# Moving one more embedding table (feature 2) from row gathers to the one-hot matmul lookup, with the group, ring and schedule sizes adapted to 15 gathered and 11 looked-up features

A Trainium2 kernel in raw Bass, reviewed for correctness before it was run.

## The reference

~~~python
import numpy as np
import jax
import jax.numpy as jnp
def _softmax(x, axis=-1):
    return jax.nn.softmax(x, axis=axis)
def _gelu(x):
    return jax.nn.gelu(x, approximate=True)
def _silu(x):
    return jax.nn.silu(x)
def _sigmoid(x):
    return jax.nn.sigmoid(x)
def _layernorm(x, axis=-1, eps=1e-05):
    m = jnp.mean(x, axis=axis, keepdims=True)
    v = jnp.var(x, axis=axis, keepdims=True)
    return (x - m) / jnp.sqrt(v + eps)
def _scatter_add(tgt, idx, src, axis=0):
    return tgt.at[idx].add(src)
def _segment_sum(src, seg, n):
    return jax.ops.segment_sum(src, seg, n)
kernel_name = 'mk_dlrm_tower_d1_rec_r8_8f63c8'
def setup_inputs(seed: int=0):
    np.random.seed(seed)
    _w = jnp.asarray
    def _rec_inputs():
        import jax
        import jax.numpy as jnp
        _tk = jax.random.key(seed)
        ids = jnp.stack([jax.random.randint(jax.random.fold_in(_tk, 200 + f), (2048,), 0, v, jnp.int32) for f, v in enumerate([1250, 1000, 1250, 12500, 1250, 1000, 125000, 1000, 1250, 1000, 12500, 1250, 1250, 1250, 1250, 1250, 1250, 1000, 1250, 1250, 1000, 1250, 1000, 12500, 1000, 1000])], axis=1)
        tbl_0 = 0.05 * jax.random.normal(jax.random.fold_in(_tk, 500 + 0), (1250, 128), jnp.float32)
        tbl_1 = 0.05 * jax.random.normal(jax.random.fold_in(_tk, 500 + 1), (1000, 128), jnp.float32)
        tbl_2 = 0.05 * jax.random.normal(jax.random.fold_in(_tk, 500 + 2), (1250, 128), jnp.float32)
        tbl_3 = 0.05 * jax.random.normal(jax.random.fold_in(_tk, 500 + 3), (12500, 128), jnp.float32)
        tbl_4 = 0.05 * jax.random.normal(jax.random.fold_in(_tk, 500 + 4), (1250, 128), jnp.float32)
        tbl_5 = 0.05 * jax.random.normal(jax.random.fold_in(_tk, 500 + 5), (1000, 128), jnp.float32)
        tbl_6 = 0.05 * jax.random.normal(jax.random.fold_in(_tk, 500 + 6), (125000, 128), jnp.float32)
        tbl_7 = 0.05 * jax.random.normal(jax.random.fold_in(_tk, 500 + 7), (1000, 128), jnp.float32)
        tbl_8 = 0.05 * jax.random.normal(jax.random.fold_in(_tk, 500 + 8), (1250, 128), jnp.float32)
        tbl_9 = 0.05 * jax.random.normal(jax.random.fold_in(_tk, 500 + 9), (1000, 128), jnp.float32)
        tbl_10 = 0.05 * jax.random.normal(jax.random.fold_in(_tk, 500 + 10), (12500, 128), jnp.float32)
        tbl_11 = 0.05 * jax.random.normal(jax.random.fold_in(_tk, 500 + 11), (1250, 128), jnp.float32)
        tbl_12 = 0.05 * jax.random.normal(jax.random.fold_in(_tk, 500 + 12), (1250, 128), jnp.float32)
        tbl_13 = 0.05 * jax.random.normal(jax.random.fold_in(_tk, 500 + 13), (1250, 128), jnp.float32)
        tbl_14 = 0.05 * jax.random.normal(jax.random.fold_in(_tk, 500 + 14), (1250, 128), jnp.float32)
        tbl_15 = 0.05 * jax.random.normal(jax.random.fold_in(_tk, 500 + 15), (1250, 128), jnp.float32)
        tbl_16 = 0.05 * jax.random.normal(jax.random.fold_in(_tk, 500 + 16), (1250, 128), jnp.float32)
        tbl_17 = 0.05 * jax.random.normal(jax.random.fold_in(_tk, 500 + 17), (1000, 128), jnp.float32)
        tbl_18 = 0.05 * jax.random.normal(jax.random.fold_in(_tk, 500 + 18), (1250, 128), jnp.float32)
        tbl_19 = 0.05 * jax.random.normal(jax.random.fold_in(_tk, 500 + 19), (1250, 128), jnp.float32)
        tbl_20 = 0.05 * jax.random.normal(jax.random.fold_in(_tk, 500 + 20), (1000, 128), jnp.float32)
        tbl_21 = 0.05 * jax.random.normal(jax.random.fold_in(_tk, 500 + 21), (1250, 128), jnp.float32)
        tbl_22 = 0.05 * jax.random.normal(jax.random.fold_in(_tk, 500 + 22), (1000, 128), jnp.float32)
        tbl_23 = 0.05 * jax.random.normal(jax.random.fold_in(_tk, 500 + 23), (12500, 128), jnp.float32)
        tbl_24 = 0.05 * jax.random.normal(jax.random.fold_in(_tk, 500 + 24), (1000, 128), jnp.float32)
        tbl_25 = 0.05 * jax.random.normal(jax.random.fold_in(_tk, 500 + 25), (1000, 128), jnp.float32)
        _rk = jax.random.fold_in(_tk, 7)
        r_dense_features = -0.000520686 + 1.00062 * jax.random.normal(jax.random.fold_in(_rk, 101), (2048, 128), jnp.float32)
        W_top1 = 0.0405887 * jax.random.normal(jax.random.fold_in(_tk, 801), (607, 512), jnp.float32)
        W_top2 = 0.0441942 * jax.random.normal(jax.random.fold_in(_tk, 802), (512, 256), jnp.float32)
        W_top3 = 0.0625 * jax.random.normal(jax.random.fold_in(_tk, 803), (256, 1), jnp.float32)
        b_top1 = jnp.zeros((512,), jnp.float32)
        b_top2 = jnp.zeros((256,), jnp.float32)
        return (r_dense_features, ids, tbl_0, tbl_1, tbl_2, tbl_3, tbl_4, tbl_5, tbl_6, tbl_7, tbl_8, tbl_9, tbl_10, tbl_11, tbl_12, tbl_13, tbl_14, tbl_15, tbl_16, tbl_17, tbl_18, tbl_19, tbl_20, tbl_21, tbl_22, tbl_23, tbl_24, tbl_25, W_top1, b_top1, W_top2, b_top2, W_top3)
    r_dense_features, ids, tbl_0, tbl_1, tbl_2, tbl_3, tbl_4, tbl_5, tbl_6, tbl_7, tbl_8, tbl_9, tbl_10, tbl_11, tbl_12, tbl_13, tbl_14, tbl_15, tbl_16, tbl_17, tbl_18, tbl_19, tbl_20, tbl_21, tbl_22, tbl_23, tbl_24, tbl_25, W_top1, b_top1, W_top2, b_top2, W_top3 = _rec_inputs()
    def _L0_rec_setup():
        import jax, jax.numpy as jnp
        import numpy as np
        F = 26
        B, D = (2048, 128)
        _IU0, _IU1 = np.triu_indices(F + 1, k=1)
        _IU0 = jnp.asarray(_IU0)
        _IU1 = jnp.asarray(_IU1)
        key = jax.random.key(seed)
        k1, k2 = jax.random.split(key)
        dense_features = jax.random.normal(k1, (B, D), dtype=jnp.float32)
        sparse_features = jax.random.normal(k2, (B, F, D), dtype=jnp.float32)
        return {'dense_features': dense_features, 'sparse_features': sparse_features}
    _L0_rec_all = _L0_rec_setup()
    _L0_rec_in = {k: v for k, v in _L0_rec_all.items() if k in ()}
    del _L0_rec_all
    return {'r_dense_features': r_dense_features, 'ids': ids, 'tbl_0': tbl_0, 'tbl_1': tbl_1, 'tbl_2': tbl_2, 'tbl_3': tbl_3, 'tbl_4': tbl_4, 'tbl_5': tbl_5, 'tbl_6': tbl_6, 'tbl_7': tbl_7, 'tbl_8': tbl_8, 'tbl_9': tbl_9, 'tbl_10': tbl_10, 'tbl_11': tbl_11, 'tbl_12': tbl_12, 'tbl_13': tbl_13, 'tbl_14': tbl_14, 'tbl_15': tbl_15, 'tbl_16': tbl_16, 'tbl_17': tbl_17, 'tbl_18': tbl_18, 'tbl_19': tbl_19, 'tbl_20': tbl_20, 'tbl_21': tbl_21, 'tbl_22': tbl_22, 'tbl_23': tbl_23, 'tbl_24': tbl_24, 'tbl_25': tbl_25, 'W_top1': W_top1, 'b_top1': b_top1, 'W_top2': W_top2, 'b_top2': b_top2, 'W_top3': W_top3}
def reference(r_dense_features, ids, tbl_0, tbl_1, tbl_2, tbl_3, tbl_4, tbl_5, tbl_6, tbl_7, tbl_8, tbl_9, tbl_10, tbl_11, tbl_12, tbl_13, tbl_14, tbl_15, tbl_16, tbl_17, tbl_18, tbl_19, tbl_20, tbl_21, tbl_22, tbl_23, tbl_24, tbl_25, W_top1, b_top1, W_top2, b_top2, W_top3):
    import jax
    import jax.numpy as jnp
    def _L0_rec_ref(dense_features, sparse_features):
        import jax, jax.numpy as jnp
        import numpy as np
        F = 26
        B, D = (2048, 128)
        _IU0, _IU1 = np.triu_indices(F + 1, k=1)
        _IU0 = jnp.asarray(_IU0)
        _IU1 = jnp.asarray(_IU1)
        combined = jnp.concatenate([dense_features[:, None, :], sparse_features], axis=1)
        interactions = jnp.einsum('bfd,bgd->bfg', combined, combined)
        interactions_flat = interactions[:, _IU0, _IU1]
        return jnp.concatenate([dense_features, interactions_flat], axis=1)
    e = jnp.stack([tbl_0[ids[:, 0]], tbl_1[ids[:, 1]], tbl_2[ids[:, 2]], tbl_3[ids[:, 3]], tbl_4[ids[:, 4]], tbl_5[ids[:, 5]], tbl_6[ids[:, 6]], tbl_7[ids[:, 7]], tbl_8[ids[:, 8]], tbl_9[ids[:, 9]], tbl_10[ids[:, 10]], tbl_11[ids[:, 11]], tbl_12[ids[:, 12]], tbl_13[ids[:, 13]], tbl_14[ids[:, 14]], tbl_15[ids[:, 15]], tbl_16[ids[:, 16]], tbl_17[ids[:, 17]], tbl_18[ids[:, 18]], tbl_19[ids[:, 19]], tbl_20[ids[:, 20]], tbl_21[ids[:, 21]], tbl_22[ids[:, 22]], tbl_23[ids[:, 23]], tbl_24[ids[:, 24]], tbl_25[ids[:, 25]]], axis=1)
    z = _L0_rec_ref(r_dense_features, e)
    z = z.reshape(z.shape[0], -1)
    h = jnp.concatenate([z, r_dense_features], axis=1)
    h = jnp.maximum(h @ W_top1 + b_top1, 0.0)
    h = jnp.maximum(h @ W_top2 + b_top2, 0.0)
    y = h @ W_top3
    return y
_drawn_inputs = setup_inputs
def setup_inputs(seed=0):
    import zlib
    import numpy as np
    out = dict(_drawn_inputs(seed))
    spreads = {'b_top1': (0.0, 0.1), 'b_top2': (0.0, 0.1)}
    factors = {}
    for name, (base, spread) in spreads.items():
        noise = np.random.default_rng([zlib.crc32(name.encode()), seed]).standard_normal(out[name].shape)
        drawn = base * np.exp(spread * noise) if base else spread * noise
        out[name] = jnp.asarray(drawn.astype(out[name].dtype))
    for name, factor in factors.items():
        out[name] = (out[name] * factor).astype(out[name].dtype)
    return out
~~~

## The kernel before

This version passed the check below.

~~~python
from contextlib import ExitStack
import numpy as np
import concourse.bass as bass
from concourse import mybir
F32, F32R, I32 = mybir.dt.float32, mybir.dt.float32r, mybir.dt.int32
ALU = mybir.AluOpType
RELU = mybir.ActivationFunctionType.Relu
P = 128
BATCH, D, FEATURES = 2048, 128, 26
TILES = BATCH // P
PER_BLOCK = 4
BLOCKS = TILES // PER_BLOCK
LAST = BLOCKS - 1
COLS = PER_BLOCK * P
PER_HALF = 2
HALF_COLS = PER_HALF * P
VECTORS = FEATURES + 1
REACH = (VECTORS - 1) // 2
PAIRS = VECTORS * REACH
H1, H2 = 512, 256
LAYER1, LAYER2 = H1 // P, H2 // P
LOOKED_UP = {0: 1250, 1: 1000, 5: 1000, 7: 1000, 9: 1000, 17: 1000, 20: 1000, 22: 1000, 24: 1000, 25: 1000}
LOOK_FEATURES = list(LOOKED_UP)
ROW_FEATURES = [f for f in range(FEATURES) if f not in LOOKED_UP]
N_ROW, N_LOOK = len(ROW_FEATURES), len(LOOK_FEATURES)
LOOKS = BLOCKS * N_LOOK
SLOT_VECTORS = [0] + [f + 1 for f in ROW_FEATURES] + [f + 1 for f in LOOK_FEATURES]
LOOK_SLOT = 1 + N_ROW
ROWS_K = 125
ROWS_SPRAY = ROWS_K - ROWS_K % 16
CHUNKS = [LOOKED_UP[f] // ROWS_K for f in LOOK_FEATURES]
TABLE_PLACES = 4
HOT_PLACES = 20
ID_PLACES = 3
LOOK_PLACES = 15
SPLIT_AHEAD = 2
HIGH, LOW = range(2)
IN_GROUP = 4
N_GROUPS = N_ROW // IN_GROUP
IN_QUAD = 4
QUADS = P // IN_QUAD
AT_ONCE = 2
SQUARE = AT_ONCE * VECTORS
HALF_P = P // AT_ONCE
SPAN = P // IN_QUAD
LOADED = VECTORS + SPAN
PER_BANK = 8
FILLS = QUADS // PER_BANK
WRAPPED = VECTORS + REACH
F_PER_K = P // REACH
K_PAIRS = F_PER_K * REACH
K_TILES = 1 + PAIRS // K_PAIRS
PAIR_SLICES = K_TILES - 1
STORES = 2 * IN_QUAD
PAIR_LOADS = PAIR_SLICES * IN_QUAD
WEIGHT_LOADS = 7
SHORT_BANKS, LOOK_BANKS, OUT_BANKS = N_GROUPS, 2, 2
UNITS = [(m, 0, COLS) for m in range(LAST)] + [(LAST, 0, HALF_COLS), (LAST, HALF_COLS, HALF_COLS + P),
                                               (LAST, HALF_COLS + P, COLS)]
STORED = [(t, PER_HALF) for t in range(0, TILES - PER_HALF, PER_HALF)] + [(TILES - 2, 1), (TILES - 1, 1)]
OUTS = LAYER1 + LAYER2 + 1
FIRST, SECOND, THIRD = range(LAYER1), range(LAYER1, LAYER1 + LAYER2), LAYER1 + LAYER2
HALVES_AFTER = [6, 5, 5, 4]
FIRST_MOVES = [(0, 8), (8, N_LOOK)]
LOOKS_BEFORE_TURN = 4
def halves(s):
    c = CHUNKS[s % N_LOOK]
    return [range(c // 2), range(c // 2, c)]
def chunks_before(s):
    return s // N_LOOK * sum(CHUNKS) + sum(CHUNKS[:s % N_LOOK])
HALF_ENDS = [chunks_before(s) + part[-1] + 1 for s in range(LOOKS) for part in halves(s)]
def look_steps(half):
    s, h = divmod(half, 2)
    part = list(halves(s)[h])
    return [("look", s, part[:2]), ("look", s, part[2:])]
def out_steps(v):
    return ([("product", v, i, k) for i in FIRST for k in range(K_TILES)]
            + [("product", v, i, k) for i in SECOND for k in range(LAYER1)] + [("third", v)])
def matmuls(step):
    return 2 * len(step[2]) if step[0] == "look" else 2
def merge(looks, outs, spread):
    at = [(spread * (i + 0.5) / len(looks), 0, i) for i in range(len(looks))]
    at += [((i + 0.5) / len(outs), 1, i) for i in range(len(outs))]
    return [(looks, outs)[which][i] for _, which, i in sorted(at)]
def work_after(t):
    m, u = divmod(t, PER_BLOCK)
    if m == LAST:
        half, one, two = out_steps(LAST), out_steps(LAST + 1), out_steps(LAST + 2)
        return [out_steps(LAST - 1)[:12], out_steps(LAST - 1)[12:-1], half[:6],
                half[6:-1] + one[:2] + half[-1:] + one[2:-1] + two[:2] + one[-1:] + two[2:]][u]
    first = (m + 1) * 2 * N_LOOK + sum(HALVES_AFTER[:u])
    looks = [step for half in range(first, first + HALVES_AFTER[u]) for step in look_steps(half)]
    outs = out_steps(m - 1)[6 * u:6 * u + 6] if m > 0 else []
    return merge(looks, outs, 0.8 if u == PER_BLOCK - 1 else 1.0)
def steps_after(t):
    ahead = [("turn", t + 1, g) for g in range(N_GROUPS) if t + 1 < TILES]
    m, u = divmod(t, PER_BLOCK)
    if m > 1 and u == 0:
        ahead = out_steps(m - 2)[-1:] + ahead
    if t == TILES - 2:
        ahead = ahead + out_steps(LAST - 1)[-1:]
    return ahead + work_after(t)
STEPS = [steps_after(t) for t in range(TILES)]
START = [step for half in range(2 * N_LOOK) for step in look_steps(half)]
START[4 * LOOKS_BEFORE_TURN:4 * LOOKS_BEFORE_TURN] = [("turn", 0, g) for g in range(N_GROUPS)]
def done_in(steps):
    ends = []
    for step in steps:
        if step[0] == "turn":
            ends.append(step)
        elif step[0] == "look" and step[2][-1] == CHUNKS[step[1] % N_LOOK] - 1:
            ends.append(("look", step[1]))
        elif step[0] == "third":
            ends.append(("out", step[1], THIRD))
        elif step[0] == "product" and step[3] == (K_TILES if step[2] in FIRST else LAYER1) - 1:
            ends.append(("out", step[1], step[2]))
    return ends
ENDS = [done_in(steps) for steps in STEPS]
def looks_in(t):
    return [end[1] for end in ENDS[t] if end[0] == "look"]
def moves_by(t):
    return sum(len(move_parts(tile)) for tile in range(t + 1))
def move_parts(t):
    m, u = divmod(t, PER_BLOCK)
    wrap = -m * N_LOOK % LOOK_PLACES
    parts = FIRST_MOVES if u == 0 else [(0, N_LOOK)]
    cut = []
    for a, b in parts:
        cut += [(a, wrap), (wrap, b)] if a < wrap < b else [(a, b)]
    return cut
def out_number(v, i):
    return v * OUTS + i
def part_of(t):
    h = next(h for h, (first, tiles) in enumerate(STORED) if first <= t < first + tiles)
    return h, t - STORED[h][0]
def unit_parts(v):
    return [h for h, (first, _) in enumerate(STORED) if unit_of(first)[0] == v]
def unit_of(t):
    m, u = divmod(t, PER_BLOCK)
    v = next(v for v, (of, a, b) in enumerate(UNITS) if of == m and a <= u * P < b)
    return v, u - UNITS[v][1] // P
def unit_tiles(v):
    return (UNITS[v][2] - UNITS[v][1]) // P
def pair_rows():
    at = {}
    for a in range(VECTORS):
        for b in range(a + 1, VECTORS):
            at[a, b] = D + len(at)
    rows = []
    for f in range(VECTORS):
        for k in range(1, REACH + 1):
            pair = SLOT_VECTORS[f], SLOT_VECTORS[(f + k) % VECTORS]
            rows.append(at[min(pair), max(pair)])
    return rows
def build(nc, dense, ids, ids_by_feature, tables, W1, b1, W2, b2, W3, y):
    with ExitStack() as ctx:
        def sb(name, shape, dt=F32):
            return ctx.enter_context(nc.sbuf_tensor(name, shape, dt))
        def sem(name):
            return ctx.enter_context(nc.semaphore(name))
        def bank(name):
            return ctx.enter_context(nc.psum_tensor(name, [P, 512], F32))
        all_ids = sb("all_ids", [P, TILES, N_ROW], I32)
        spread_ids = sb("spread_ids", [P, ID_PLACES, COLS], I32)
        rows = sb("rows", [P, 2, N_ROW, D])
        whole_table, low_table, high_table = [], [], []
        for i in range(TABLE_PLACES):
            shape = [P, max(CHUNKS[s % N_LOOK] for s in range(i, LOOKS, TABLE_PLACES)), D]
            with nc.sbuf_tensor(f"whole_table{i}", shape, F32) as whole:
                pass
            whole_table.append(whole)
            low_table.append(sb(f"low_table{i}", shape, F32R))
            high_table.append(sb(f"high_table{i}", shape, F32R))
        table_parts = [high_table, low_table]
        one_hot = sb("one_hot", [P, HOT_PLACES, COLS], F32R)
        chunk_row = {c: sb(f"chunk_row{c}", [P, c]) for c in sorted(set(CHUNKS))}
        identity = sb("identity", [P, P])
        looked_up = sb("looked_up", [P, LOOK_PLACES, COLS])
        all_combined = sb("all_combined", [P, P * VECTORS + LOADED - SQUARE])
        combined = all_combined[:, 0:P * VECTORS].rearrange("d (p v) -> d p v", v=VECTORS)
        all_dots = sb("all_dots", [P, SQUARE * PER_HALF * QUADS])
        dense_cols = sb("dense_cols", [P, 2, COLS])
        pairs = sb("pairs", [P, PAIR_SLICES, COLS])
        with nc.sbuf_tensor("w1_again", [P, H1], F32) as w1_again:
            pass
        hidden1 = sb("hidden1", [P, LAYER1, COLS])
        hidden2 = sb("hidden2", [P, LAYER2, PER_BLOCK, P])
        w1 = sb("w1", [P, K_TILES, H1])
        w2 = sb("w2", [P, LAYER1, H2])
        w3 = sb("w3", [P, LAYER2])
        bias1 = sb("bias1", [P, LAYER1])
        bias2 = sb("bias2", [P, LAYER2])
        y_sb = sb("y_sb", [P, TILES])
        block_scratch = [nc.dram_tensor(f"block_scratch{i}", (P, WRAPPED, PER_HALF * QUADS), F32).ap() for i in range(2)]
        last_scratch = [nc.dram_tensor(f"last_scratch{i}", (P, WRAPPED, STORED[2 * LAST + i][1] * QUADS), F32).ap()
                        for i in range(len(STORED) - 2 * LAST)]
        short_bank = [bank(f"short_bank{i}") for i in range(SHORT_BANKS)]
        look_bank = [bank(f"look_bank{i}") for i in range(LOOK_BANKS)]
        out_bank = [bank(f"out_bank{i}") for i in range(OUT_BANKS)]
        ids_loaded = sem("ids_loaded")
        spread_loaded = [sem(f"spread_loaded{i}") for i in range(ID_PLACES)]
        table_loaded = [sem(f"table_loaded{i}") for i in range(TABLE_PLACES)]
        table_high = sem("table_high")
        table_split = sem("table_split")
        weights_loaded = sem("weights_loaded")
        weights_folded = sem("weights_folded")
        identity_cleared = sem("identity_cleared")
        constants_ready = sem("constants_ready")
        gathered = [[sem(f"gathered{i}_{g}") for g in range(N_GROUPS)] for i in range(2)]
        dense_loaded = [sem(f"dense_loaded{i}") for i in range(2)]
        one_hot_ready = sem("one_hot_ready")
        half_done = sem("half_done")
        look_copied = sem("look_copied")
        look_moved = sem("look_moved")
        turned_done = sem("turned_done")
        even_copied = sem("even_copied")
        odd_copied = sem("odd_copied")
        dense_copied = sem("dense_copied")
        dots_done = sem("dots_done")
        dots_copied = sem("dots_copied")
        out_done = sem("out_done")
        out_copied = sem("out_copied")
        late_copied = sem("late_copied")
        scratch_stored = [sem(f"scratch_stored{i}") for i in range(5)]
        pairs_loaded = [sem(f"pairs_loaded{i}") for i in range(4)]
        y_stored = sem("y_stored")
        block = ctx.enter_context(nc.Block())
        ids_by_tile = ids.rearrange("(p t) f -> p t f", t=TILES)
        def fill_bank(b):
            return short_bank[N_GROUPS - FILLS + b]
        def group_views(t, g):
            slot = 1 + g * IN_GROUP
            return (combined[:, :, slot:slot + IN_GROUP],
                    short_bank[g][:].rearrange("d (s p) -> d p s", s=IN_GROUP))
        def landed(t, g):
            return gathered[t % 2][g], (t // 2 + 1) * 16 * IN_GROUP
        def part_stored(h):
            if h < 2 * LAST:
                return scratch_stored[h % 2], STORES * 16 * (h // 2 + 1)
            return scratch_stored[2 + h - 2 * LAST], STORES * 16
        def loaded(v):
            return pairs_loaded[max(0, v - LAST + 1)], PAIR_LOADS * len(unit_parts(v)) * 16 * (v + 1 if v < LAST else 1)
        def copied(n):
            return (out_copied, n + 1) if n < LAST * OUTS else (late_copied, n + 1 - LAST * OUTS)
        def dots_of(h):
            first, tiles = STORED[h]
            at = first % PER_HALF * SQUARE * QUADS
            return all_dots[:, at:at + SQUARE * tiles * QUADS].rearrange("p (c q) -> p c q", c=SQUARE)
        def scratch_of(h):
            return block_scratch[h % 2] if h < 2 * LAST else last_scratch[h - 2 * LAST]
        def store_dots(h, j):
            to, of = scratch_of(h)[j * SPAN:(j + 1) * SPAN], dots_of(h)
            row, c = j // AT_ONCE * HALF_P + j % AT_ONCE * VECTORS, j % AT_ONCE * VECTORS
            return [(to[:, 1:VECTORS, :], of[row:row + SPAN, c + 1:c + VECTORS, :]),
                    (to[:, VECTORS:WRAPPED, :], of[row:row + SPAN, c:c + REACH, :])]
        def load_pairs(v, h, k, j):
            first, tiles = STORED[h]
            u = first - UNITS[v][0] * PER_BLOCK - UNITS[v][1] // P
            to = pairs[0:K_PAIRS, k, UNITS[v][1]:UNITS[v][2]].rearrange("p (j q) -> p j q", j=IN_QUAD)
            step = WRAPPED + 1
            at = step * F_PER_K * k + 1
            of = scratch_of(h)[j * SPAN:(j + 1) * SPAN].rearrange("f g q -> (f g) q")[at:at + step * F_PER_K]
            of = of.rearrange("(f k) q -> f k q", k=step)[:, 0:REACH]
            return to[:, j, u * QUADS:(u + tiles) * QUADS], of
        def bias_and_place(v, i):
            m, a, b = UNITS[v]
            of = out_bank[out_number(v, i) % OUT_BANKS]
            if i in FIRST:
                return bias1[:, i:i + 1], hidden1[:, i, a:b], of[:, 0:b - a]
            o = i - LAYER1
            return (bias2[:, o:o + 1],
                    hidden2[:, o, a // P:b // P, :].rearrange("h u (i j) -> h j u i", j=IN_QUAD),
                    of[:, 0:b - a].rearrange("h (j u i) -> h j u i", j=IN_QUAD, u=unit_tiles(v)))
        def result_and_place(v):
            m, a, b = UNITS[v]
            return (y_sb[:, m * PER_BLOCK + a // P:m * PER_BLOCK + b // P],
                    out_bank[out_number(v, THIRD) % OUT_BANKS][:, a // P:b // P])
        @block.sync
        def _(sp):
            def load_dense(m):
                if m > 1:
                    sp.wait_ge(out_done, out_number(m - 2, LAYER1))
                    sp.wait_ge(dense_copied, (m - 1) * PER_BLOCK)
                sp.dma_start(dense_cols[:, m % 2, :], dense[:, m * COLS:(m + 1) * COLS]).then_inc(dense_loaded[m % 2], 16)
            def load_ids(s):
                m, n = divmod(s, N_LOOK)
                i = s % ID_PLACES
                sp.dma_start(spread_ids[:, i, :], ids_by_feature[m:m + 1, n, :].to_broadcast([P, COLS])).then_inc(
                    spread_loaded[i], 16)
            def load_table(s):
                n, i = s % N_LOOK, s % TABLE_PLACES
                t = tables[LOOK_FEATURES[n]].rearrange("(p c) d -> p c d", c=CHUNKS[n])
                for a, b in ((0, ROWS_SPRAY), (ROWS_SPRAY, ROWS_K)):
                    sp.dma_start(whole_table[i][a:b, 0:CHUNKS[n], :], t[a:b]).then_inc(table_loaded[i], 16)
            def load_ahead(s):
                if s + ID_PLACES < LOOKS:
                    sp.wait_ge(one_hot_ready, 2 * (s + 1))
                    load_ids(s + ID_PLACES)
                if s + TABLE_PLACES < LOOKS:
                    sp.wait_ge(half_done, 2 * (s + 1))
                    load_table(s + TABLE_PLACES)
            def load_weights():
                sp.dma_start(w1[:, 0, :], W1[0:D, :]).then_inc(weights_loaded, 16)
                sp.dma_start(w1_again[:], W1[D + PAIRS:D + PAIRS + D, :]).then_inc(weights_loaded, 16)
                sp.dma_start(w1[0:K_PAIRS, 1:K_TILES, :],
                             W1[D:D + PAIRS, :].rearrange("(k p) n -> p k n", p=K_PAIRS)).then_inc(weights_loaded, 16)
                sp.dma_start(w2[:], W2.rearrange("(k p) n -> p k n", p=P)).then_inc(weights_loaded, 16)
                with nc.allow_non_contiguous_dma(reason="a few hundred words of biases, once"):
                    sp.dma_start(w3[:], W3.rearrange("(k p) o -> p (k o)", p=P)).then_inc(weights_loaded, 16)
                    sp.dma_start(bias1[:], b1.rearrange("(k p) -> p k", p=P)).then_inc(weights_loaded, 16)
                    sp.dma_start(bias2[:], b2.rearrange("(k p) -> p k", p=P)).then_inc(weights_loaded, 16)
            def store_part(h, samples):
                sp.wait_ge(dots_copied, sum(STORED[h]) * FILLS)
                if h > 1 and h % 2 == 0 and h < 2 * LAST:
                    sp.wait_ge(*loaded(h // 2 - 1))
                for j in samples:
                    for to, of in store_dots(h, j):
                        sp.dma_start(to, of).then_inc(part_stored(h)[0], 16)
            def load_part(h, samples):
                v = unit_of(STORED[h][0])[0]
                sp.wait_ge(*part_stored(h))
                if v > 0:
                    sp.wait_ge(out_done, out_number(UNITS[v][0] - 1, LAYER1))
                for j in samples:
                    for k in range(PAIR_SLICES):
                        to, of = load_pairs(v, h, k, j)
                        sp.dma_start(to, of).then_inc(loaded(v)[0], 16)
            sp.dma_start(all_ids[:], ids_by_tile).then_inc(ids_loaded, 16)
            for s in range(ID_PLACES):
                load_ids(s)
                load_table(s)
            for s in range(ID_PLACES, TABLE_PLACES):
                load_table(s)
            load_dense(0)
            load_dense(1)
            for s in range(N_LOOK):
                load_ahead(s)
            load_weights()
            for t in range(TILES):
                m, u = divmod(t, PER_BLOCK)
                looks = looks_in(t)
                last = t == TILES - 1
                ends = [h for h, part in enumerate(STORED) if t + 1 == sum(part)]
                for h in ends:
                    if h % 2 == 1 and h < 2 * LAST:
                        load_part(h - 1, range(IN_QUAD))
                    store_part(h, range(IN_QUAD // 2) if last else range(IN_QUAD))
                for s in looks[:1]:
                    load_ahead(s)
                for h in ends:
                    if h % 2 == 1 or h >= 2 * LAST:
                        load_part(h, range(IN_QUAD // 2) if last else range(IN_QUAD))
                for s in looks[1:]:
                    load_ahead(s)
                if u == PER_BLOCK - 2 and m > 0 and m + 1 < BLOCKS:
                    load_dense(m + 1)
            sp.wait_ge(*copied(LAST * OUTS - 1))
            sp.wait_ge(*copied(len(UNITS) * OUTS - 1))
            sp.dma_start(y.rearrange("(p t) o -> p (t o)", t=TILES), y_sb[:]).then_inc(y_stored, 16)
            sp.wait_ge(y_stored, 16)
        @block.gpsimd
        def _(pool):
            def gather(t):
                for slot in range(N_ROW):
                    nc.gpsimd.indirect_dma_start(
                        rows[:, t % 2, slot, :], None, tables[ROW_FEATURES[slot]][:, :],
                        bass.IndirectOffsetOnAxis(ap=all_ids[:, t, slot:slot + 1], axis=0)).then_inc(
                            gathered[t % 2][slot // IN_GROUP], 16)
            nc.gpsimd.memset(identity[:], 0.0).then_inc(identity_cleared, 1)
            nc.gpsimd.memset(all_combined[:, P * VECTORS:], 0.0).then_inc(constants_ready, 1)
            for c in chunk_row:
                nc.gpsimd.iota(chunk_row[c][:], pattern=[[1, c]], base=0, channel_multiplier=c,
                               allow_small_or_imprecise_dtypes=True).then_inc(constants_ready, 1)
            pool.wait_ge(identity_cleared, 1)
            nc.gpsimd.affine_select(out=identity[:], in_=identity[:], compare_op=ALU.not_equal, fill=1.0, base=0,
                                    pattern=[[-1, P]], channel_multiplier=1).then_inc(constants_ready, 1)
            pool.wait_ge(ids_loaded, 16)
            gather(0)
            gather(1)
            for t in range(TILES - 2):
                pool.wait_ge(turned_done, (t + 1) * N_GROUPS)
                gather(t + 2)
        @block.tensor
        def _(pe):
            def look_up(s, chunks):
                c_all = CHUNKS[s % N_LOOK]
                if chunks[0] == 0:
                    if s >= LOOK_BANKS:
                        pe.wait_ge(look_copied, s - LOOK_BANKS + 1)
                    pe.wait_ge(table_split, s + 1)
                h = int(chunks[0] >= c_all // 2)
                pe.wait_ge(one_hot_ready, 2 * s + h + 1)
                for c in chunks:
                    for part in (HIGH, LOW):
                        last = nc.tensor.matmul(look_bank[s % LOOK_BANKS][:], table_parts[part][s % TABLE_PLACES][0:ROWS_K, c, :],
                                                one_hot[0:ROWS_K, (chunks_before(s) + c) % HOT_PLACES, :],
                                                start=(c == 0 and part == HIGH), stop=(c == c_all - 1 and part == LOW))
                if chunks[-1] in (c_all // 2 - 1, c_all - 1):
                    last.then_inc(half_done, 1)
            def out_use(v, i):
                return out_bank[out_number(v, i) % OUT_BANKS]
            def wait_for_bank(v, i):
                if out_number(v, i) >= OUT_BANKS:
                    pe.wait_ge(*copied(out_number(v, i) - OUT_BANKS))
            def product(v, i, k):
                m, a, b = UNITS[v]
                if k == 0:
                    wait_for_bank(v, i)
                if i in FIRST:
                    if i == 0 and k == 0:
                        pe.wait_ge(weights_folded, 1)
                        pe.wait_ge(dense_loaded[m % 2], (m // 2 + 1) * 16)
                    if i == 0 and k == 1:
                        pe.wait_ge(*loaded(v))
                    rows_k, last_k = (P if k == 0 else K_PAIRS), K_TILES - 1
                    weight = w1[0:rows_k, k, i * P:(i + 1) * P]
                    of = dense_cols[:, m % 2, a:b] if k == 0 else pairs[0:K_PAIRS, k - 1, a:b]
                else:
                    o, last_k = i - LAYER1, LAYER1 - 1
                    pe.wait_ge(*copied(out_number(v, k)))
                    weight, of = w2[:, k, o * P:(o + 1) * P], hidden1[:, k, a:b]
                last = nc.tensor.matmul(out_use(v, i)[:, 0:b - a], weight, of, start=(k == 0), stop=(k == last_k))
                if k == last_k:
                    last.then_inc(out_done, 1)
            def third(v):
                m, a, b = UNITS[v]
                wait_for_bank(v, THIRD)
                pe.wait_ge(*copied(out_number(v, THIRD) - 1))
                for u in range(a // P, b // P):
                    for k in range(LAYER2):
                        last = nc.tensor.matmul(out_use(v, THIRD)[:, u:u + 1], hidden2[:, k, u, :], w3[:, k:k + 1],
                                                start=(k == 0), stop=(k == LAYER2 - 1))
                last.then_inc(out_done, 1)
            def turn_group(t, g):
                if t > 0 and g >= N_GROUPS - FILLS:
                    pe.wait_ge(dots_copied, t * FILLS - N_GROUPS + g + 1)
                if t == 0 and g == 0:
                    pe.wait_ge(constants_ready, 2 + len(chunk_row))
                pe.wait_ge(*landed(t, g))
                for q in range(IN_GROUP):
                    last = nc.tensor.transpose(short_bank[g][:, q * P:(q + 1) * P], rows[:, t % 2, g * IN_GROUP + q, :],
                                               identity[:])
                last.then_inc(turned_done, 1)
            def dot_tile(t):
                pe.wait_ge(even_copied, (t + 1) * N_GROUPS // 2)
                pe.wait_ge(odd_copied, (t + 1) * N_GROUPS // 2)
                pe.wait_ge(dense_copied, t + 1)
                pe.wait_ge(look_moved, moves_by(t))
                for b in range(FILLS):
                    for q in range(PER_BANK):
                        for j in range(0, IN_QUAD, AT_ONCE):
                            at = ((b * PER_BANK + q) * IN_QUAD + j) * VECTORS
                            row = j // AT_ONCE * HALF_P
                            last = nc.tensor.matmul(fill_bank(b)[row:row + LOADED, q * SQUARE:(q + 1) * SQUARE],
                                                    all_combined[:, at:at + LOADED], all_combined[:, at:at + SQUARE],
                                                    start=True, stop=True)
                    last.then_inc(dots_done, 1)
            def work(steps):
                for kind, *of in steps:
                    if kind == "look":
                        look_up(*of)
                    elif kind == "product":
                        product(*of)
                    elif kind == "third":
                        third(*of)
                    else:
                        turn_group(*of)
            work(START)
            for t in range(TILES):
                dot_tile(t)
                work(STEPS[t])
        @block.scalar
        def _(act):
            def high_part(s):
                if s >= LOOKS:
                    return
                i, c = s % TABLE_PLACES, CHUNKS[s % N_LOOK]
                if s >= TABLE_PLACES:
                    act.wait_ge(half_done, 2 * (s - TABLE_PLACES + 1))
                act.wait_ge(table_loaded[i], (s // TABLE_PLACES + 1) * 32)
                nc.scalar.copy(high_table[i][0:ROWS_K, 0:c, :], whole_table[i][0:ROWS_K, 0:c, :]).then_inc(table_high, 1)
            def copy_look(s):
                if s >= LOOK_PLACES:
                    act.wait_ge(look_moved, moves_by((s - LOOK_PLACES) // N_LOOK * PER_BLOCK + PER_BLOCK - 1))
                act.wait_ge(half_done, 2 * (s + 1))
                nc.scalar.copy(looked_up[:, s % LOOK_PLACES, :], look_bank[s % LOOK_BANKS][:]).then_inc(look_copied, 1)
            def wait_for_tile(t):
                if t > 0:
                    act.wait_ge(dots_done, t * FILLS)
            def move_looks(t, of_part):
                m, u = divmod(t, PER_BLOCK)
                for a, b in move_parts(t):
                    if u == 0 and not of_part[0] <= a < of_part[1]:
                        continue
                    s = m * N_LOOK + a
                    act.wait_ge(look_copied, m * N_LOOK + b)
                    wait_for_tile(t)
                    place = s % LOOK_PLACES
                    nc.scalar.copy(combined[:, :, LOOK_SLOT + a:LOOK_SLOT + b],
                                   looked_up[:, place:place + b - a, u * P:(u + 1) * P].rearrange("d n p -> d p n")).then_inc(
                                       look_moved, 1)
            def copy_dense(t):
                m, u = divmod(t, PER_BLOCK)
                v, place = unit_of(t)
                _, a, b = UNITS[v]
                act.wait_ge(dense_loaded[m % 2], (m // 2 + 1) * 16)
                wait_for_tile(t)
                nc.scalar.copy(
                    combined[:, :, 0].rearrange("d (i j) -> d j i", j=IN_QUAD),
                    dense_cols[:, m % 2, a:b].rearrange("d (j u i) -> d u j i", j=IN_QUAD, u=unit_tiles(v))[:, place]).then_inc(
                        dense_copied, 1)
            def copy_group(t, g):
                act.wait_ge(turned_done, t * N_GROUPS + g + 1)
                wait_for_tile(t)
                to, of = group_views(t, g)
                nc.scalar.copy(to, of).then_inc(odd_copied, 1)
            def copy_dots(t, b):
                h, place = part_of(t)
                if h > 0 and place == 0 and b == 0:
                    act.wait_ge(*part_stored(min(h - 1, 2 * LAST)))
                act.wait_ge(dots_done, t * FILLS + b + 1)
                at = place * QUADS + b * PER_BANK
                nc.scalar.copy(dots_of(h)[:, :, at:at + PER_BANK],
                               fill_bank(b)[:, 0:PER_BANK * SQUARE].rearrange("p (q c) -> p c q", q=PER_BANK)).then_inc(
                                   dots_copied, 1)
            def copy_out(v, i):
                if (v, i) == (0, 0):
                    act.wait_ge(weights_loaded, WEIGHT_LOADS * 16)
                act.wait_ge(out_done, out_number(v, i) + 1)
                if i == THIRD:
                    to, of = result_and_place(v)
                    nc.scalar.copy(to, of).then_inc(out_copied, 1)
                else:
                    bias, to, of = bias_and_place(v, i)
                    nc.scalar.activation(to, of, RELU, bias=bias).then_inc(out_copied, 1)
            def copy_ends(ends):
                for kind, *of in ends:
                    if kind == "turn":
                        t, g = of
                        if g % 2 == 1:
                            copy_group(t, g)
                        if g == N_GROUPS - 1 and t > 0:
                            move_looks(t, FIRST_MOVES[0])
                    elif kind == "look":
                        s, = of
                        copy_look(s)
                        m, n = divmod(s, N_LOOK)
                        if m == 0 and n == FIRST_MOVES[0][1] - 1:
                            move_looks(0, FIRST_MOVES[0])
                        if n == N_LOOK - 1:
                            move_looks(m * PER_BLOCK, FIRST_MOVES[1])
                        high_part(s + SPLIT_AHEAD)
                    elif of[0] < LAST:
                        copy_out(*of)
            for s in range(SPLIT_AHEAD):
                high_part(s)
            start = done_in(START)
            copy_ends(start[:LOOKS_BEFORE_TURN])
            copy_dense(0)
            copy_ends(start[LOOKS_BEFORE_TURN:])
            for t in range(TILES):
                for b in range(FILLS):
                    copy_dots(t, b)
                if t + 1 < TILES:
                    copy_dense(t + 1)
                    copy_ends(ENDS[t])
            v, h = len(UNITS) - 1, len(STORED) - 1
            act.wait_ge(dots_copied, TILES * FILLS)
            for j in range(IN_QUAD // 2, IN_QUAD):
                for to, of in store_dots(h, j):
                    nc.scalar.dma_start(to, of).then_inc(part_stored(h)[0], 16)
            act.wait_ge(*part_stored(h))
            act.wait_ge(out_done, out_number(LAST - 1, LAYER1))
            for j in range(IN_QUAD // 2, IN_QUAD):
                for k in range(PAIR_SLICES):
                    to, of = load_pairs(v, h, k, j)
                    nc.scalar.dma_start(to, of).then_inc(loaded(v)[0], 16)
        @block.vector
        def _(dve):
            def split_table(s):
                i, c = s % TABLE_PLACES, CHUNKS[s % N_LOOK]
                dve.wait_ge(table_high, s + 1)
                nc.vector.tensor_tensor(low_table[i][0:ROWS_K, 0:c, :], whole_table[i][0:ROWS_K, 0:c, :],
                                        high_table[i][0:ROWS_K, 0:c, :], ALU.subtract).then_inc(table_split, 1)
            def make_half(half):
                s, h = divmod(half, 2)
                c_all = CHUNKS[s % N_LOOK]
                if h == 0:
                    dve.wait_ge(spread_loaded[s % ID_PLACES], (s // ID_PLACES + 1) * 16)
                if HALF_ENDS[half] > HOT_PLACES:
                    last_read = HALF_ENDS[half] - 1 - HOT_PLACES
                    dve.wait_ge(half_done, 1 + next(i for i, end in enumerate(HALF_ENDS) if last_read < end))
                for c in halves(s)[h]:
                    to, of = one_hot[:, (chunks_before(s) + c) % HOT_PLACES, :], spread_ids[:, s % ID_PLACES, :]
                    row = chunk_row[c_all][:, c:c + 1]
                    if s < N_LOOK:
                        last = nc.vector.tensor_scalar(to, of, row, None, ALU.is_equal)
                    else:
                        last = nc.vector.tensor_tensor(to, of, row.to_broadcast([P, COLS]), ALU.is_equal)
                last.then_inc(one_hot_ready, 1)
                if h == 1:
                    split_table(s)
            def copy_group(t, g):
                dve.wait_ge(turned_done, t * N_GROUPS + g + 1)
                if t > 0:
                    dve.wait_ge(dots_done, t * FILLS)
                to, of = group_views(t, g)
                nc.vector.tensor_copy(to, of).then_inc(even_copied, 1)
            def copy_out(v, i):
                dve.wait_ge(out_done, out_number(v, i) + 1)
                if i == THIRD:
                    to, of = result_and_place(v)
                    nc.vector.tensor_copy(to, of).then_inc(late_copied, 1)
                else:
                    bias, to, of = bias_and_place(v, i)
                    nc.vector.tensor_scalar(to, of, bias, 0.0, ALU.add, ALU.max).then_inc(late_copied, 1)
            def make(made, count):
                for half in range(made, min(made + count, 2 * LOOKS)):
                    make_half(half)
                return min(made + count, 2 * LOOKS)
            dve.wait_ge(constants_ready, 2 + len(chunk_row))
            made = make(0, 2 * LOOKS_BEFORE_TURN + 2)
            for g in range(0, N_GROUPS, 2):
                copy_group(0, g)
            made = make(made, 2 * N_LOOK - made + 4)
            dve.wait_ge(weights_loaded, WEIGHT_LOADS * 16)
            nc.vector.tensor_tensor(w1[:, 0, :], w1[:, 0, :], w1_again[:], ALU.add).then_inc(weights_folded, 1)
            for t in range(LAST * PER_BLOCK):
                for g in range(0, N_GROUPS, 2):
                    copy_group(t + 1, g)
                made = make(made, HALVES_AFTER[t % PER_BLOCK])
            for t in range(LAST * PER_BLOCK, TILES):
                if t + 1 < TILES:
                    for g in range(0, N_GROUPS, 2):
                        copy_group(t + 1, g)
                for kind, *of in ENDS[t]:
                    if kind == "out" and of[0] >= LAST:
                        copy_out(*of)
_INS = (['r_dense_features', 'ids'] + [f'tbl_{i}' for i in range(FEATURES)]
        + ['W_top1', 'b_top1', 'W_top2', 'b_top2', 'W_top3'])
def kernel(**inputs):
    import concourse.bacc as bacc
    from concourse.bass_utils import run_bass_kernel_spmd as run
    nc = bacc.Bacc("TRN2", target_bir_lowering=False, num_devices=1)
    order = list(range(D)) + pair_rows() + list(range(D + PAIRS, D + PAIRS + D))
    arrays, args = {}, {}
    for name in _INS:
        a = np.asarray(inputs[name])
        if name == 'W_top1':
            a = a[np.array(order)]
        if name == 'ids':
            a = a[:, ROW_FEATURES]
        if name == 'r_dense_features':
            a = a.reshape(QUADS, IN_QUAD, TILES, D)
            columns = []
            for m, first, last in UNITS:
                t = a[:, :, m * PER_BLOCK + first // P:m * PER_BLOCK + last // P, :]
                columns.append(t.transpose(3, 1, 2, 0).reshape(D, last - first))
            a = np.concatenate(columns, axis=1)
        a = np.ascontiguousarray(a)
        arrays["in_" + name] = a
        args[name] = nc.dram_tensor("in_" + name, a.shape, mybir.dt.from_np(a.dtype), kind="ExternalInput").ap()
    a = np.asarray(inputs['ids'])[:, LOOK_FEATURES].reshape(P, BLOCKS, PER_BLOCK, N_LOOK)
    a = np.ascontiguousarray(a.transpose(1, 3, 2, 0).reshape(BLOCKS, N_LOOK, COLS))
    arrays["in_ids_by_feature"] = a
    by_feature = nc.dram_tensor("in_ids_by_feature", a.shape, mybir.dt.from_np(a.dtype), kind="ExternalInput").ap()
    y = nc.dram_tensor("out_y", (BATCH, 1), F32, kind="ExternalOutput").ap()
    build(nc, args['r_dense_features'], args['ids'], by_feature, [args[f'tbl_{i}'] for i in range(FEATURES)],
          args['W_top1'], args['b_top1'], args['W_top2'], args['b_top2'], args['W_top3'], y)
    return run(nc, [arrays], core_ids=[0]).results[0]["out_y"]
~~~

## The change

The version serves feature 2 (1250 rows) through the one-hot lookup matmuls instead of an indirect row gather, so each tile issues 15 gathers instead of 16. The last transpose group therefore holds three rows: `GROUP_ROWS` carries the size of each group, and on tile 0 the unused quarter of that group's PSUM bank is filled from the identity, so that the later full-partition copy of the dots reads initialised memory. `HALVES_AFTER` becomes `[6, 6, 5, 5]` to spread 22 lookup halves over a block of four tiles. `LOOK_PLACES` becomes 17.

~~~diff
--- before.py
+++ after.py
@@ -18,9 +18,10 @@
 REACH = (VECTORS - 1) // 2
 PAIRS = VECTORS * REACH
 H1, H2 = 512, 256
 LAYER1, LAYER2 = H1 // P, H2 // P
-LOOKED_UP = {0: 1250, 1: 1000, 5: 1000, 7: 1000, 9: 1000, 17: 1000, 20: 1000, 22: 1000, 24: 1000, 25: 1000}
+LOOKED_UP = {0: 1250, 1: 1000, 5: 1000, 7: 1000, 9: 1000, 17: 1000, 20: 1000, 22: 1000, 24: 1000, 25: 1000,
+             2: 1250}
 LOOK_FEATURES = list(LOOKED_UP)
 ROW_FEATURES = [f for f in range(FEATURES) if f not in LOOKED_UP]
 N_ROW, N_LOOK = len(ROW_FEATURES), len(LOOK_FEATURES)
 LOOKS = BLOCKS * N_LOOK
@@ -31,13 +32,14 @@
 CHUNKS = [LOOKED_UP[f] // ROWS_K for f in LOOK_FEATURES]
 TABLE_PLACES = 4
 HOT_PLACES = 20
 ID_PLACES = 3
-LOOK_PLACES = 15
+LOOK_PLACES = 17
 SPLIT_AHEAD = 2
 HIGH, LOW = range(2)
 IN_GROUP = 4
-N_GROUPS = N_ROW // IN_GROUP
+N_GROUPS = -(-N_ROW // IN_GROUP)
+GROUP_ROWS = [min(IN_GROUP, N_ROW - g * IN_GROUP) for g in range(N_GROUPS)]
 IN_QUAD = 4
 QUADS = P // IN_QUAD
 AT_ONCE = 2
 SQUARE = AT_ONCE * VECTORS
@@ -59,9 +61,9 @@
                                                (LAST, HALF_COLS + P, COLS)]
 STORED = [(t, PER_HALF) for t in range(0, TILES - PER_HALF, PER_HALF)] + [(TILES - 2, 1), (TILES - 1, 1)]
 OUTS = LAYER1 + LAYER2 + 1
 FIRST, SECOND, THIRD = range(LAYER1), range(LAYER1, LAYER1 + LAYER2), LAYER1 + LAYER2
-HALVES_AFTER = [6, 5, 5, 4]
+HALVES_AFTER = [6, 6, 5, 5]
 FIRST_MOVES = [(0, 8), (8, N_LOOK)]
 LOOKS_BEFORE_TURN = 4
 def halves(s):
     c = CHUNKS[s % N_LOOK]
@@ -229,12 +231,12 @@
         def fill_bank(b):
             return short_bank[N_GROUPS - FILLS + b]
         def group_views(t, g):
             slot = 1 + g * IN_GROUP
-            return (combined[:, :, slot:slot + IN_GROUP],
-                    short_bank[g][:].rearrange("d (s p) -> d p s", s=IN_GROUP))
+            return (combined[:, :, slot:slot + GROUP_ROWS[g]],
+                    short_bank[g][:, 0:GROUP_ROWS[g] * P].rearrange("d (s p) -> d p s", s=GROUP_ROWS[g]))
         def landed(t, g):
-            return gathered[t % 2][g], (t // 2 + 1) * 16 * IN_GROUP
+            return gathered[t % 2][g], (t // 2 + 1) * 16 * GROUP_ROWS[g]
         def part_stored(h):
             if h < 2 * LAST:
                 return scratch_stored[h % 2], STORES * 16 * (h // 2 + 1)
             return scratch_stored[2 + h - 2 * LAST], STORES * 16
@@ -436,11 +438,13 @@
                     pe.wait_ge(dots_copied, t * FILLS - N_GROUPS + g + 1)
                 if t == 0 and g == 0:
                     pe.wait_ge(constants_ready, 2 + len(chunk_row))
                 pe.wait_ge(*landed(t, g))
-                for q in range(IN_GROUP):
+                for q in range(GROUP_ROWS[g]):
                     last = nc.tensor.transpose(short_bank[g][:, q * P:(q + 1) * P], rows[:, t % 2, g * IN_GROUP + q, :],
                                                identity[:])
+                for q in range(GROUP_ROWS[g], IN_GROUP if t == 0 else 0):
+                    last = nc.tensor.transpose(short_bank[g][:, q * P:(q + 1) * P], identity[:], identity[:])
                 last.then_inc(turned_done, 1)
             def dot_tile(t):
                 pe.wait_ge(even_copied, (t + 1) * N_GROUPS // 2)
                 pe.wait_ge(odd_copied, (t + 1) * N_GROUPS // 2)
~~~

## The check

The check is the build for the chip, then a run in the instruction-level simulator with its race detector on. The run must end, and the outputs must be finite and agree with the reference within bounds. The ways it can end:

A. it passes
B. a data race: two accesses to the same memory (SBUF, PSUM or DRAM) that nothing orders, a PSUM bank conflict among them
C. a semaphore race: a wait that different increments can meet, or an increment or clear that is not ordered with a wait and can change what the wait sees
D. deadlock or hang: instructions wait on each other for ever, whether the build finds the cycle, the simulator stops, or the run times out
E. NaN or inf turns up in an output or on the way
F. wrong values: finite, but they differ from the reference by more than the check allows
G. a read of memory that was never written or still holds another tile's data, or an access out of bounds
H. the build refuses the kernel: no space, an operand or instruction that the hardware rules do not allow, or a check of the builder such as low-precision accumulation
I. the chip stops the program with an error

## The review, before the run

**Derived sizes.** `N_ROW` = 15, `N_LOOK` = 11, `LOOKS` = 44, `N_GROUPS` = 4 and `GROUP_ROWS` = [4, 4, 4, 3]. `CHUNKS` = [10, eight nine times, 10], which sums to 92. Slots 1..15 come from groups and 16..26 from lookups, so `combined` is fully covered. `pair_rows` and both id layouts follow the same feature lists.

**The short group's PSUM bank (least trusted).** `fill_bank(3)` is `short_bank[3]`.
- The dots write rows 0..58 and 64..122. `copy_dots` reads all 128 partitions of columns 0..431.
- Three transposes reach only columns 0..383. Rows 59..63 and 123..127 of columns 384..431 would then be unwritten.
- At t == 0, `range(GROUP_ROWS[g], IN_GROUP if t == 0 else 0)` writes columns 384..511 on all partitions. Nothing un-writes them later; `start=True` clears bits, not data, and the passing version already read elements whose bits were cleared.
- `store_dots` stops at rows 58 and 122, so the filler never leaves the chip.
- `identity` is ready: PE waited on `constants_ready` at group 0, and the count is 1 + 2 + 1 = 4.
- The filler comes before `last.then_inc(turned_done, 1)`. The dots wait for `odd_copied`, which follows `turned_done`, so they are ordered after it.

**Gather semaphores.** Slots 12..14 add 48 per tile to group 3, and `landed` waits for `16 * GROUP_ROWS[g]` per trip. `turned_done` still gains four per tile, and `even_copied` and `odd_copied` gain two each. Safe.

**`looked_up` ring.** `copy_look` for n >= 6 overwrites a place of the previous block, so it waits for that block's u = 3 move.
- Cumulative halves are 6, 12, 17, 22. Looks 0..5 end by u = 1 and look 6 ends in u = 2.
- In the u = 2 ends, the turn for tile u = 3 and its `move_looks` come before look 6. ACT therefore does not wait on its own later instruction. 17 = 11 + 6 is exactly enough.
- Wraps for blocks 0..3 are 0, 6, 12 and 1. The cuts are (0,6),(6,8),(8,11) for block 1 and (0,1),(1,8),(8,11) for block 3. All stay within places 0..16, and `moves_by` counts the same parts.
- The first move of a block needs 8 looks. 17 halves finish eight looks before u = 3, as needed.

**`one_hot` ring.** DVE runs four halves ahead. Four halves hold at most 5·4 = 20 chunks = `HOT_PLACES`, so the wait never names a half beyond PE's current tile. The prologue makes 26 halves. Half 25 ends at chunk 110 and last_read is 89, so it needs `half_done` >= 22, which START supplies.

**Tables and ids.** `split_table(s)` needs `high_part(s)`, issued at `copy_look(s-2)`. DVE reaches half M+3 in the tile where PE ends at M-1, which matches `SPLIT_AHEAD`. Loads of table s+4 and ids s+3 precede every use, including look 8, which is split across u = 2 and u = 3. SP's `load_part` waits at u = 3 depend on SP's own earlier stores and on earlier PE work. No cycle found.

**SBUF.** All four table places now need 10 chunks, since s % 11 reaches 0 or 10 in each: 40 KiB instead of 36. `looked_up` adds 4 KiB and `rows` gives back 1.
- Large items: tables 40960, `one_hot` 40960, `looked_up` 34816, `rows` 15360, `all_combined` 13844, `all_dots` 13824. With everything else the total is about 202400 bytes per partition.
- The Trainium skill's SBUF page gives about 208 KiB usable, or 212992 bytes. It fits with about 10 KiB to spare.
- `whole_table` and `low_table` keep equal shapes, so the alias still holds.
- PSUM uses 4 + 2 + 2 = 8 banks.

**Shapes and numerics.** 1250 = 125·10, so table 2 uses the same path as table 0. The float32r high/low split is unchanged. The three-row `group_views` writes slots 13..15 and does not touch slot 16.

Chances: A 88, B 2, C 1, D 2, E 1, F 1, G 2, H 3, I 0.

Forecast: A.

## The result

The version passed the check.

## An earlier try

An earlier version of this change read memory that it had not written, or went out of bounds:

~~~text
RuntimeError: Attempt to read data for psum tensor short_bank3 (id: 4) accessed memory that's partially uninitialized
~~~

From that version to this one:

~~~diff
--- before.py
+++ after.py
@@ -442,6 +442,8 @@
                 for q in range(GROUP_ROWS[g]):
                     last = nc.tensor.transpose(short_bank[g][:, q * P:(q + 1) * P], rows[:, t % 2, g * IN_GROUP + q, :],
                                                identity[:])
+                for q in range(GROUP_ROWS[g], IN_GROUP if t == 0 else 0):
+                    last = nc.tensor.transpose(short_bank[g][:, q * P:(q + 1) * P], identity[:], identity[:])
                 last.then_inc(turned_done, 1)
             def dot_tile(t):
                 pe.wait_ge(even_copied, (t + 1) * N_GROUPS // 2)
~~~

## Which parts matter

Each of these was run through the same check:

- the change without its part at lines 22 to 22 (from `LOOKED_UP = {0: 1250, 1: 1000, 5: 1000, 7: 1000, 9: 1000, 17: 1000, 20`) of the kernel before: read memory that it had not written, or went out of bounds ("RuntimeError: Attempt to read data for sbuf tensor low_table0 (id: 10) accessed memory that's potentially conflicting with /   - whole_table0 (line 170, ")
- the change without its part at lines 35 to 35 (from `LOOK_PLACES = 15`) of the kernel before: deadlocked ("DeadlockException: Deadlock detected! / simulate(): machine quiescent with 6 timeline(s) still parked — deadlock: /   core 0 I-170: parked on SemWait { wait: SyncWait { sync_type: semaphore, id: 125, ant_name: Some("half_done"), wait_mode: sem_ge_imm, wait_value: Some(36), wait_reg: None }, receive_overhead_ns: 0 }")

## Why

**The last quarter of `short_bank3`.** `copy_dots` reads columns `0:PER_BANK * SQUARE`, that is 0..431, on all 128 partitions.
- The dot matmuls write `LOADED` = 59 rows from 0 and from 64, so rows 59..63 and 123..127 get nothing from them. On those rows a group of three transposes covers only columns 0..383.
- The earlier try lacked the filler and stopped on a "partially uninitialized" read of `short_bank3`. The message names no instruction, but `group_views` reads only the written 384 columns there, so the reader must be `copy_dots`.
- The loop `for q in range(GROUP_ROWS[g], IN_GROUP if t == 0 else 0)` writes the missing quarter. It comes before `last.then_inc(turned_done, 1)`. The dots wait for `odd_copied`, which follows `turned_done`.
- One filling on tile 0 is enough for the check: the version passed with no filler on later tiles. The filler never reaches the scratch, because `store_dots` takes rows 0..58 and 64..122.

**The `looked_up` ring.** `copy_look(s)` with s >= `LOOK_PLACES` waits for the u = 3 move of an earlier block.
- With 17 places the first such lookup is 17. PE's halves after tiles 0 and 1 are 22..27 and 28..33, so lookups 11..13 and 14..16 end there and lookup 17 ends after tile 2.
- `steps_after(2)` begins with the turns of tile 3. ACT therefore issues `move_looks(3, ...)` before `copy_look(17)`.
- With 15 places the first waiter is `copy_look(15)`, in `ENDS[1]`. The move it needs is ACT's fifth (`moves_by(3)` = 5), issued in `ENDS[2]`, later in the same ACT program. ACT waits for its own later instruction.
- The run with 15 places deadlocked. In code order SP reaches `load_ahead(17)` after `load_ahead(16)`, and that call waits for `half_done` >= 36. PE has finished lookups 0..16, which gives 34. It stands at the turn of tile 3, before lookup 17, waiting for `dots_copied` from the stopped ACT. The reported wait value 36 fits SP's wait.
- By the same count 16 places would fail too, since lookup 16 also ends after tile 1 (not run).

**Schedule total against table count.** `HALVES_AFTER` sums to 22 = 2 · 11.
- The run with the old `LOOKED_UP` had 20 halves per block under a schedule of 22. `work_after(3)` then covers halves 37..41, and `work_after(4)` starts again at 40, so lookup 20 is done twice.
- After the first pass `half_done` is 20 + 22 = 42. That lets `load_ahead(20)` issue `load_table(24)`, the load for lookup 24, into `whole_table0`, which shares bytes with `low_table0`. The second pass reads `low_table0`.
- The reported conflict between exactly these two tensors fits. The message as printed does not name the trip.
- The opposite slip, `[6, 5, 5, 4]` with 11 tables, would leave the last lookup of each later block undone. `dot_tile` would then wait for a move that is never issued (not run).

**Gather counts.** Group 3 receives 3 · 16 = 48 per tile, and `landed` waits for `16 * GROUP_ROWS[g]` per trip. Keeping `IN_GROUP` there would ask for 64 and hang (not run).

**The `one_hot` ring.** Feature 2 at the end puts two ten-chunk tables side by side across a block boundary. Four halves can now hold 20 chunks, exactly `HOT_PLACES`, and the wait then names the half four earlier. The passing run covers this.

**Not settled.** The free SBUF margin is known only from the review's sum; the pass shows only that the layout was accepted. No run left out the `GROUP_ROWS` or `HALVES_AFTER` parts alone. No time was measured.

## On a chip

The rows that stopped the earlier try are never stored, so by the code they cannot change the output. The Trainium skill's PSUM page says a chip keeps earlier data in PSUM and lets it be read, so a chip run would not have shown that fault. Whether the float32r high/low split keeps the same accuracy on silicon, and whether the change saves time, rests on nothing shown.

## The review in hindsight

The forecast was right. Two steps decided it, and the runs bear out both.

The first was the count of what the three transposes and the 59-row dots leave unwritten: "Rows 59..63 and 123..127 of columns 384..431 would then be unwritten." The earlier try failed on exactly that bank, and the filler closes it.

The second was placing `copy_look` against the u = 3 move in ACT's own order, ending in "17 = 11 + 6 is exactly enough." The run with 15 places deadlocked, as that count requires.

The review listed the cumulative halves up to 22 but did not state that this total must equal 2 · 11; the run with the old `LOOKED_UP` shows a mismatch of the two failing. It closed "No cycle found" for tables and ids in fewer lines than the rings received, but the pass agrees with it.

## What to carry to other kernels

When a group gets a short last member, look for a later full-width reader of the same PSUM bank, and count which rows and columns the shorter writes leave untouched.
When a ring's slot is freed by a later instruction of the same engine, write down that engine's order and check that the wait never comes before its own release; that order sets a lower bound on the ring's depth.
When a schedule list and an item count are set separately, check that they agree: a surplus repeats work, and a repeat can read a buffer that completion counts have already released.
